# A change to a kernel

A Trainium2 kernel in raw Bass. Each change is traced through the code before it is run; then its result is given, and at the end why.

## The inputs

The reference program's inputs, by name, type and shape:

~~~text
L0_attn_x: float32 [2, 1024, 128]
L0_attn_ln_gamma: float32 [128]
L0_attn_ln_beta: float32 [128]
L0_attn_w_qkv: float32 [128, 3072]
L0_attn_w_out: float32 [1024, 128]
L0_ffn_switch_w: float32 [128, 8]
L0_ffn_switch_b: float32 [8]
L0_ffn_w1: float32 [8, 128, 512]
L0_ffn_b1: float32 [8, 512]
L0_ffn_w2: float32 [8, 512, 128]
L0_ffn_b2: float32 [8, 128]
L1_attn_Wq: float32 [128, 128]
L1_attn_bq: float32 [128]
L1_attn_Wk: float32 [128, 128]
L1_attn_bk: float32 [128]
L1_attn_Wv: float32 [128, 128]
L1_attn_bv: float32 [128]
L1_attn_Wo: float32 [128, 128]
L1_attn_bo: float32 [128]
L1_ffn_W_r: float32 [128, 128]
L1_ffn_W_k: float32 [128, 128]
L1_ffn_W_v: float32 [128, 128]
L1_ffn_mu_r: float32 [128]
L1_ffn_mu_k: float32 [128]
~~~

## The kernel

This version passes the check below. Parts that the changes do not touch are left out, as marked.

~~~python
from contextlib import ExitStack
import numpy as np
import concourse.bass as bass
from concourse import mybir
P = 128
B, N, D = 2, 1024, 128
T = B * N // P
TB = N // P
H0, DH0 = 16, 64
PAIRS = B * H0 // 2
HP = H0 // 2
SLOTS = 2 * TB
E, F = 8, 512
FC = F // P
H1, DH1, WIN = 16, 8, 32
HG = 4
EPS = 1e-5
STAGE = "all"
ALU = mybir.AluOpType
ACT = mybir.ActivationFunctionType
AX = mybir.AxisListType
F32 = mybir.dt.float32
F32R = mybir.dt.float32r
def spread(ap, shape):
    return ap.rearrange("p (n o) -> p n o", o=1).broadcast_to(shape)
class Core:
    def __init__(self, nc, stack):
        self.nc, self.stack = nc, stack
        self.x = self.sb("residual", [P, T, D], F32)
        self.xT = self.sb("normed_T", [P, B * N], F32)
        self.ident = self.sb("ident", [P, P], F32)
    def sb(self, name, shape, dt):
        return self.stack.enter_context(self.nc.sbuf_tensor(name, shape, dt))
    def sem(self, name):
        return self.stack.enter_context(self.nc.semaphore(name))
def normalize(nc, core, tag, first_load=None, affine=None):
    LOADS = 4
    rounds = 2 if affine else 1
    with ExitStack() as st:
        sb = lambda n, s: st.enter_context(nc.sbuf_tensor(f"{tag}_{n}", s, F32))
# ... lines 41 to 45 left out
        tp = [st.enter_context(nc.psum_tensor(f"{tag}_tp{i}", [P, 512], F32)) for i in range(4)]
# ... lines 47 to 55 left out
        TL = T // LOADS
        with nc.Block() as block:
            if first_load is not None:
                @block.sync
                def _(sp):
                    rows = first_load.rearrange("b (t p) d -> p (b t) d", p=P)
                    for i in range(LOADS):
                        sp.dma_start(core.x[:, i * TL:(i + 1) * TL, :], rows[:, i * TL:(i + 1) * TL, :]).then_inc(x_loaded[i], 16)
                    for i, v in enumerate(affine):
                        sp.dma_start(gb[:, i:i + 1], v.rearrange("(d o) -> d o", o=1)).then_inc(affine_loaded, 16)
                @block.gpsimd
                def _(pool):
                    nc.gpsimd.memset(core.ident[:], 0.0).then_inc(ident_ready, 1)
                    pool.wait_ge(ident_ready, 1)
                    nc.gpsimd.affine_select(out=core.ident[:], in_=core.ident[:], compare_op=ALU.not_equal, fill=1.0,
                                            base=0, pattern=[[-1, P]], channel_multiplier=1).then_inc(ident_ready, 1)
# ... lines 72 to 74 left out
                def step(ins):
                    steps[0] += 1
                    ins.then_inc(dve_step, 1)
                    dve.wait_ge(dve_step, steps[0])
# ... lines 79 to 102 left out
            def _(pe):
                if first_load is not None:
                    pe.wait_ge(ident_ready, 2)
                for t in range(T):
                    if t % 4 == 0:
                        pe.wait_ge(xn_ready, t // 4 + 1)
                    ins = nc.tensor.transpose(tp[t // 4][:, t % 4 * P:(t % 4 + 1) * P], xn[:, t, :], core.ident[:])
                    if t % 4 == 3:
                        ins.then_inc(xnT_ready, 1)
            @block.scalar
            def _(act):
# ... lines 114 to 118 left out
                for i in range(T // 4):
# ... lines 120 to 123 left out
                    else:
                        nc.scalar.activation(dst, tp[i][:], ACT.Copy).then_inc(copied, 1)
def rotary_attention(nc, core, rope, w_qkv, w_out):
    with ExitStack() as st:
        sb = lambda n, s, dt=F32: st.enter_context(nc.sbuf_tensor(f"a0_{n}", s, dt))
        ps = lambda n, s: st.enter_context(nc.psum_tensor(f"a0_{n}", s, F32))
# ... lines 130 to 142 left out
        probs_T = [sb(f"probs_T{i}", [P, 2, TB, 256]) for i in range(2)]
# ... lines 144 to 148 left out
        rden_b = sb("rden_b", [P, 256])
        attn_T = sb("attn_T", [P, 256])
        score_ps = [ps(f"score{i}", [P, N]) for i in range(2)]
        tr_ps = [ps(f"tr{i}", [P, 512]) for i in range(2)]
        out_ps = ps("out", [P, 512])
# ... lines 154 to 162 left out
        STACKED = [64, 128]
        scores_ready, negmax_ready, probs_ready = sem("scores_ready"), sem("negmax_ready"), sem("probs_ready")
        tr_ready = [sem("tr_lo_ready"), sem("tr_hi_ready")]
        tr_copied = [sem("tr_lo_copied"), sem("tr_hi_copied")]
        misc_ready, misc_free = sem("misc_ready"), sem("misc_free")
        pv_done, attn_ready, rden_ready, rden_col_ready = (sem(n) for n in ("pv_done", "attn_ready", "rden_ready", "rden_col_ready"))
        ITEM_SLOTS = [0, 1, 2, 3, 4, 5, 6, 7, 8, 9, 10, 11, 14, 15]
        ITEMS, FIRST_ITEMS = len(ITEM_SLOTS), 6
        ITEM = {s: FIRST_ITEMS + i for i, s in enumerate(ITEM_SLOTS)}
        LAST_ITEM = {2: FIRST_ITEMS, 3: FIRST_ITEMS + 1, 7: FIRST_ITEMS + 2}
        PAIRS2 = PAIRS // 2
        def unit(s):
            return 2 * (s // 4) + s % 4 // 2, s % 2
        def progress(it, par):
            return lambda m, c: it * (2 * m) + (par * m + c)
        LAST = lambda m, c: m * PAIRS + c
        BEFORE = lambda m, c: -m + c
        with nc.Block() as block:
            @block.sync
            def _(sp):
                def load_operands(col, row):
                    sp.dma_start(w_cur[:], w_qkv.rearrange("d (c n) -> d c n", c=3)[:, :, bass.ds(col, P)])\
                        .then_inc(operands_loaded, 16)
                    sp.dma_start(xn_cur[:], core.xT[:, bass.ds(row, N)]).then_inc(operands_loaded, 16)
                def swap_halves(i):
                    for r in range(4):
                        sp.dma_start(rot[i][32 * r:32 * r + 32, :], raw[i][32 * (r ^ 1):32 * (r ^ 1) + 32, :])\
                            .then_inc(swapped[i], 16)
                def stack_q(par):
                    for h in range(2):
                        rows = slice(64 * h, 64 * h + 64)
                        sp.dma_start(q_stack[par][h][0:64, :].bitcast(F32), hi[0][rows, :].bitcast(F32)).then_inc(stacked[0], 16)
                        sp.dma_start(q_stack[par][h][64:128, :].bitcast(F32), lo[0][rows, :].bitcast(F32)).then_inc(stacked[0], 16)
                def stack_k(par):
                    for h in range(2):
                        rows = slice(64 * h, 64 * h + 64)
                        for part, src in enumerate((hi[1], lo[1])):
                            for half in range(2):
                                sp.dma_start(k_stack[par][h][part][64 * half:64 * half + 64, :].bitcast(F32), src[rows, :].bitcast(F32))\
                                    .then_inc(stacked[1], 16)
                load_operands(0, 0)
                sp.dma_start(tables[:], rope.rearrange("t p n -> p t n")).then_inc(tables_loaded, 16)
                sp.wait_ge(misc_free, 2)
                swap_halves(0)
                sp.wait_ge(misc_free, 4)
                swap_halves(1)
                sp.wait_ge(misc_ready, FIRST_ITEMS)
# ... lines 210 to 214 left out
                with sp.Fori(0, PAIRS2) as it:
                    for par in range(2):
# ... lines 217 to 220 left out
                        for i, slot in ((0, 1), (1, 5)):
                            sp.wait_ge(misc_free, at(ITEMS, ITEM[slot] + 1))
                            sp.wait_ge(summed[i], at(1, 1))
                            swap_halves(i)
                        sp.wait_ge(lo_ready[0], at(1, 2))
                        stack_q(1 - par)
                        sp.wait_ge(misc_ready, at(ITEMS, ITEM[7] + 1))
                        sp.dma_start(wo_cur[:], w_out[bass.ds(wo_row, P), :]).then_inc(wo_loaded, 16)
                        sp.wait_ge(misc_ready, at(ITEMS, ITEM[9] + 1))
                        load_operands(next_col, next_row)
                        sp.wait_ge(lo_ready[1], at(1, 2))
# ... lines 232 to 236 left out
            def _(pool):
# ... lines 238 to 246 left out
                def spread_rden(at, grp):
                    pool.wait_ge(rden_col_ready, at(4, grp + 1))
                    nc.gpsimd.tensor_tensor(rden[:], spread(rden_col[:], [P, 4, 64]), ones[:], ALU.mult).then_inc(rden_ready, 1)
                def sums_and_rests(at, parts=(0, 1)):
                    for i in parts:
                        pool.wait_ge(rotated[i], at(2, 4))
                        nc.gpsimd.tensor_tensor(raw[i][:], raw[i][:], rot[i][:], ALU.add).then_inc(summed[i], 1)
                        pool.wait_ge(hi_ready[i], at(1, 2))
                        nc.gpsimd.tensor_tensor(lo[i][:], raw[i][:], hi[i][:].bitcast(F32), ALU.subtract)\
                            .then_inc(lo_ready[i], 1)
# ... lines 257 to 268 left out
            def _(pe):
                def project_T(i, half):
                    nc.tensor.matmul(misc_ps[:], w_cur[:, i, :], xn_cur[:, half * 512:half * 512 + 512],
                                     start=True, stop=True).then_inc(misc_ready, 1)
                def project_v(half):
                    for t in range(4):
                        last = nc.tensor.matmul(misc_ps[:, t * P:t * P + P], xn_cur[:, (4 * half + t) * P:(4 * half + t + 1) * P],
                                                w_cur[:, 2, :], start=True, stop=True)
                    last.then_inc(misc_ready, 1)
                def scores(s, par):
                    tile, h = unit(s)
                    for half in range(2):
                        cols = slice(half * 512, half * 512 + 512)
                        for part in range(2):
                            last = nc.tensor.matmul(score_ps[s % 2][:, cols], q_stack[par][h][:, tile * P:tile * P + P],
                                                    k_stack[par][h][part][:, cols], start=part == 0, stop=part == 1)
                    last.then_inc(scores_ready, 1)
                def transposes(s):
                    for k in range(TB):
                        last = nc.tensor.transpose(tr_ps[k // 4][:, k % 4 * P:k % 4 * P + P],
                                                   probs[s % 4][:, k * P:k * P + P], core.ident[:])
                        if k % 4 == 3:
                            last.then_inc(tr_ready[k // 4], 1)
                def slot(s, par, at, item, last=False):
                    if not last or s == 0:
# ... lines 294 to 301 left out
                    if not last or s == 0:
                        for i in range(2):
                            pe.wait_ge(tr_copied[i], at(SLOTS, s))
                        transposes(s - 1)
                    if s in item:
                        pe.wait_ge(misc_free, at(ITEMS, item[s]))
                        if s in (0, 1, 4, 5):
                            if s == 0:
# ... lines 310 to 319 left out
                        else:
                            pe.wait_ge(attn_ready, at(4, s // 4 + 1))
                            pe.wait_ge(wo_loaded, at(16, 16 if s > 7 else 0))
                            for q in range(2):
                                ins = nc.tensor.matmul(misc_ps[:, q * P:q * P + P], attn_T[:, q * P:q * P + P], wo_cur[:],
                                                       start=True, stop=True)
                            ins.then_inc(misc_ready, 1)
                    if not last or s < 5:
                        r, grp = (s - 5) % 4, (s - 5) // 4 % 2
                        if r == 0:
                            for i in range(2):
                                pe.wait_ge(tr_copied[i], at(SLOTS, s))
                            pe.wait_ge(attn_ready, at(4, s // 4 + 1))
                            if s == 5:
                                pe.wait_ge(misc_free, at(ITEMS, 0))
                        for k in (2 * r, 2 * r + 1):
                            for h in range(2):
# ... lines 337 to 342 left out
                for k in range(FIRST_ITEMS):
                    if k:
                        pe.wait_ge(misc_free, k)
                    if k < 4:
                        project_T(k // 2, k % 2)
# ... lines 348 to 364 left out
            def _(act):
                def copy_item(dst, width=512):
                    nc.scalar.activation(dst, misc_ps[:, 0:width], ACT.Copy).then_inc(misc_free, 1)
                def copy_tr(s, i):
                    tile, h = unit((s - 1) % SLOTS)
                    nc.scalar.activation(probs_T[(s - 1) // 4 % 2][:, h, 4 * i:4 * i + 4, tile % 2 * P:tile % 2 * P + P],
                                         tr_ps[i][:].rearrange("p (k q) -> p k q", k=4), ACT.Copy).then_inc(tr_copied[i], 1)
                def slot(s, par, at, item, last=False):
                    if not last:
# ... lines 374 to 376 left out
                    if not last or s == 0:
                        for i in range(2):
                            act.wait_ge(tr_ready[i], at(SLOTS, s + 1))
                            copy_tr(s, i)
                    if s in item and s % 4 != 3:
                        act.wait_ge(misc_ready, at(ITEMS, item[s] + 1))
                        if s in (0, 1, 4, 5):
                            i = s // 4
# ... lines 385 to 403 left out
            def _(dve):
                def row_max(s):
                    nc.vector.tensor_reduce(negmax[:, s:s + 1], score_ps[s % 2][:], axis=AX.X, op=ALU.max, negate=True)\
                        .then_inc(negmax_ready, 1)
                def rotate(i, j):
                    t = (raw, rot)[j][i]
                    nc.vector.tensor_tensor(t[:], t[:], tables[:, 2 * i + j, :], ALU.mult).then_inc(rotated[i], 1)
                def split(i):
                    nc.vector.tensor_copy(hi[i][:], raw[i][:]).then_inc(hi_ready[i], 1)
                def slot(s, par, at, batch, item, last=False):
# ... lines 414 to 420 left out
                    if s % 4 == 1:
                        dve.wait_ge(pv_done, at(4, s // 4 + 1))
                        dve.wait_ge(misc_free, at(ITEMS, item[s - 3] + 1 if s > 1 else FIRST_ITEMS - 1))
                        nc.vector.tensor_tensor(attn_T[:], out_ps[:, 0:256], rden_b[:], ALU.mult).then_inc(attn_ready, 1)
                    if s % 4 == 3:
                        dve.wait_ge(misc_ready, at(ITEMS, item[s] + 1))
                        rows = core.x[:, bass.ds(batch[s > 7] * TB + 2 * ((s // 4 + 2) % 4), 2), :]
                        nc.vector.tensor_tensor(rows, misc_ps[:, 0:256].rearrange("p (t d) -> p t d", t=2), rows, ALU.add)\
                            .then_inc(misc_free, 1)
                    if not last:
                        if s in (3, 7):
# ... lines 432 to 457 left out
def experts(nc, core, sw, sb_, w1, b1, w2, b2):
    with ExitStack() as st:
        sb = lambda n, s, dt=F32: st.enter_context(nc.sbuf_tensor(f"f0_{n}", s, dt))
        ps = lambda n, s: st.enter_context(nc.psum_tensor(f"f0_{n}", s, F32))
        sem = lambda n: core.sem(f"f0_{n}")
        TG = B * N // 512
# ... lines 464 to 487 left out
        with nc.Block() as block:
            @block.sync
            def _(sp):
                def load_expert(e, par):
                    sp.dma_start(w1_cur[par][:], w1.rearrange("e d f -> d e f")[:, bass.ds(e, 1), :].rearrange("d e f -> d (e f)"))\
                        .then_inc(weights_loaded, 16)
                    sp.dma_start(w2_cur[par][:], w2.rearrange("e (c p) d -> p (e c) d", p=P)[:, bass.ds(e * FC, FC), :])\
                        .then_inc(weights_loaded, 16)
# ... lines 496 to 508 left out
            def _(pool):
                nc.gpsimd.iota(iota[:], pattern=[[1, E]], base=-E, channel_multiplier=0, allow_small_or_imprecise_dtypes=True).then_inc(iota_ready, 1)
            @block.tensor
            def _(pe):
                def hidden_of(f, tg, par):
                    nc.tensor.matmul(h_ps[f][:], w1_cur[par][:, f * P:f * P + P], core.xT[:, tg * 512:tg * 512 + 512],
                                     start=True, stop=True).then_inc(h_ready, 1)
# ... lines 516 to 558 left out
            def _(act):
                def gelu(f, k, par):
                    nc.scalar.activation(hidden[k % 2][:, f, :], h_ps[f][:], ACT.Gelu_apprx_tanh,
                                         bias=b1_cur[par][:, f:f + 1]).then_inc(h_done, 1)
                def keep_b1(e, par):
                    nc.scalar.activation(b1_cur[par][:], b1_T[:, bass.ds(e * FC, FC)], ACT.Copy).then_inc(b1_kept, 1)
                act.wait_ge(b1_ready, 1)
                nc.scalar.activation(b1_T[:], bias_ps[:, 0:E * FC], ACT.Copy).then_inc(b1_copied, 1)
                act.wait_ge(shifted_ready, 1)
                nc.scalar.activation(expd[:], shifted[:], ACT.Exp).then_inc(expd_ready, 1)
                for i in range(T // 4):
                    act.wait_ge(gt_ready, i + 1)
                    nc.scalar.activation(gates_T[:, i * 512:i * 512 + 512], bias_ps[0:E, :], ACT.Copy).then_inc(gt_copied, 1)
                act.wait_ge(b1_copied, 1)
                keep_b1(0, 0)
# ... lines 574 to 588 left out
            def _(dve):
                steps = [0]
                def step(ins):
                    steps[0] += 1
                    ins.then_inc(dve_step, 1)
                    dve.wait_ge(dve_step, steps[0])
# ... lines 595 to 608 left out
                step(nc.vector.reciprocal(total[:], total[:]))
                nc.vector.tensor_tensor(gates[:], cand[:], spread(total[:], shape), ALU.mult).then_inc(gates_ready, 1)
                dve.wait_ge(gates_ready, 1)
                step(nc.vector.tensor_copy(gates_e[:].rearrange("p e t -> p t e"), gates[:]))
# ... lines 613 to 617 left out
                with dve.Fori(0, E // 2) as it:
                    for k in range(2 * TG):
                        dve.wait_ge(y_ready, it * (2 * TG) + (k + 1))
                        for t in range(4):
                            tile = k % TG * 4 + t
                            ins = nc.vector.scalar_tensor_tensor(
                                out=core.x[:, tile, :], in0=y_ps[k % 2][:, t * P:t * P + P],
                                scalar=gates_e[:, bass.ds(it * 2 + k // TG, 1), tile], in1=core.x[:, tile, :],
                                op0=ALU.mult, op1=ALU.add)
                        ins.then_inc(y_added, 1)
def block_attention(nc, core, consts, Wq, bq, Wk, bk, Wv, bv, Wo, bo):
    G = H1 // HG
    ITERS = B * G
    GR = TB // 2
    UNITS = GR * 2 * HG
    FIX = UNITS - 2 * HG
    VT = TB + GR - 1
    with ExitStack() as st:
        sb = lambda n, s, dt=F32: st.enter_context(nc.sbuf_tensor(f"a1_{n}", s, dt))
# ... lines 637 to 642 left out
        with ExitStack() as st2:
            sb2 = lambda n, s, dt=F32: st2.enter_context(nc.sbuf_tensor(f"a1p_{n}", s, dt))
            ps2 = lambda n, s: st2.enter_context(nc.psum_tensor(f"a1p_{n}_ps", s, F32))
# ... lines 646 to 655 left out
            high = [sb2(f"high{i}", [P, 512], F32R) for i in range(2)]
            pair_sum = sb2("pair_sum", [P, B, GR, D])
            w_ps, b_ps = ps2("w", [P, 512]), ps2("b", [P, 512])
            s_ps = [ps2(f"s{i}", [P, 512]) for i in range(2)]
# ... lines 660 to 665 left out
            STEPS = 2 * G * 4
            with nc.Block() as block:
# ... lines 668 to 685 left out
                def _(pool):
# ... lines 687 to 689 left out
                    for b in range(B):
                        pairs = v_all[:, b, 0:TB, :].rearrange("p (g o) d -> p g o d", o=2)
                        ins = nc.gpsimd.tensor_tensor(pair_sum[:, b], pairs[:, :, 0, :], pairs[:, :, 1, :], ALU.add)
                    ins.then_inc(pair_ready, 1)
                    pool.wait_ge(pair_ready, 1)
                    nc.gpsimd.tensor_copy(v_all[:, :, TB + GR - 2, :], pair_sum[:, :, GR - 1, :]).then_inc(sums_ready, 1)
                    for g in reversed(range(GR - 2)):
                        pool.wait_ge(sums_ready, GR - 2 - g)
                        nc.gpsimd.tensor_tensor(v_all[:, :, TB + g, :], v_all[:, :, TB + g + 1, :], pair_sum[:, :, g + 1, :], ALU.add)\
                            .then_inc(sums_ready, 1)
                @block.tensor
# ... lines 701 to 726 left out
                def _(act):
                    act.wait_ge(wT_ready, 1)
                    nc.scalar.activation(w_T[:].rearrange("p i d -> p (i d)"), w_ps[:], ACT.Copy).then_inc(wT_copied, 1)
                    act.wait_ge(b_copied, 1)
                    for k in range(STEPS):
                        i, g = k // (4 * G), k // 4 % G
                        act.wait_ge(proj_ready, k + 1)
                        if k >= 2:
                            act.wait_ge(stack_ready, k - 1)
                        nc.scalar.activation(full[k % 2][:], s_ps[k % 2][:], ACT.Identity, bias=b_col[:, k // 4:k // 4 + 1],
                                             scale=float(DH1) ** -0.5 if i == 0 else 1.0).then_inc(full_ready, 1)
                @block.vector
                def _(dve):
# ... lines 740 to 747 left out
                    cols = b_ps[:, 0:4 * G].rearrange("p (i o) -> p i o", o=2)[:, :, 0]
                    nc.vector.tensor_scalar(b_col[:, 0:G], cols[:, 0:G], float(DH1) ** -0.5, None, ALU.mult)
                    nc.vector.tensor_copy(b_col[:, G:2 * G], cols[:, G:2 * G]).then_inc(b_copied, 1)
                    nc.vector.tensor_tensor(core.x[:], core.x[:], bo_b[:].rearrange("p (o d) -> p o d", o=1).broadcast_to([P, T, D]), ALU.add)
                    for k in range(STEPS):
                        i, g, c = k // (4 * G), k // 4 % G, k % 4
                        dve.wait_ge(full_ready, k + 1)
                        nc.vector.tensor_scalar(high[k % 2][:], full[k % 2][:], part[:, 2 * i:2 * i + 1], None, ALU.mult).then_inc(high_ready, 1)
                        dve.wait_ge(high_ready, k + 1)
                        nc.vector.scalar_tensor_tensor(out=(q_all, k_all)[i][:, g, c * 512:c * 512 + 512], in0=full[k % 2][:],
                                                       scalar=part[:, 2 * i + 1:2 * i + 2], in1=high[k % 2][:].bitcast(F32),
                                                       op0=ALU.mult, op1=ALU.add).then_inc(stack_ready, 1)
                        if k % 8 == 7:
                            q = k // 8
                            dve.wait_ge(v_ready, q + 1)
                            nc.vector.tensor_tensor(v_all[:, q // 2, q % 2 * 4:q % 2 * 4 + 4, :], v_ps[q % 2][:].rearrange("p (t d) -> p t d", t=4),
                                                    bv_b[:].rearrange("p (o d) -> p o d", o=1).broadcast_to([P, 4, D]), ALU.add).then_inc(v_added, 1)
        q_cur = [sb(f"q_cur{i}", [P, HG, 2 * P], F32R) for i in range(2)]
        k_cur = [sb(f"k_cur{i}", [P, N], F32R) for i in range(2)]
        v_cur = [sb(f"v_cur{i}", [P, VT, HG, 32]) for i in range(2)]
        zeros = sb("zeros", [P, 132], F32R)
        probs = [sb(f"probs{i}", [P, N]) for i in range(4)]
        probs_T = [sb(f"probs_T{i}", [P, TB - 1 + i, HG, 256]) for i in range(2)]
        negmax, den = sb("negmax", [P, UNITS]), sb("den", [P, UNITS])
        later = sb("later", [P, UNITS])
        more_keys = sb("more_keys", [P, GR - 1])
        rden_col = sb("rden_col", [P, 2 * HG])
        rden = sb("rden", [P, 2 * HG, 32])
        ones = sb("rden_ones", [P, 2 * HG, 32])
        rden_b, attn_T = sb("rden_b", [P, 256]), sb("attn_T", [P, 256])
        ps = lambda n, s: st.enter_context(nc.psum_tensor(f"a1_{n}", s, F32))
        score_ps = [ps(f"score{i}", [P, N]) for i in range(2)]
        tr_ps = [ps(f"tr{i}", [P, 512]) for i in range(2)]
        out_ps, misc_ps = ps("out", [P, 512]), ps("misc", [P, 512])
        q_cleared, cleared, junk_cleared, v_copied = sem("q_cleared"), sem("cleared"), sem("junk_cleared"), sem("v_copied")
        q_loaded = [sem("even_q_loaded"), sem("odd_q_loaded")]
        k_loaded = [sem("even_k_loaded"), sem("odd_k_loaded")]
        scores_ready, masked, negmax_ready, probs_ready, later_kept = (sem(n) for n in ("scores_ready", "masked", "negmax_ready", "probs_ready", "later_kept"))
        tr_ready = [sem("tr_lo_ready"), sem("tr_hi_ready")]
        tr_copied = [sem("tr_lo_copied"), sem("tr_hi_copied")]
        pv_done, attn_ready, rden_ready, rden_col_ready, den_whole = (sem(n) for n in ("pv_done", "attn_ready", "rden_ready", "rden_col_ready", "den_whole"))
        misc_ready, misc_free = sem("misc_ready"), sem("misc_free")
        ITEMS = 2 * GR
        ITEM = {2 * HG * g + q: 2 * g + q - 3 for g in range(GR) for q in (3, 4)}
        LAST_ITEM = {3: 0, 4: 1, 2 * HG + 4: 2}
        UG = 2 * HG
        Q_LOADS = 16 * HG
        ITERS2 = ITERS // 2
        def unit(s):
            s %= UNITS
            return s // UG, s // HG % 2 + 2 * (s // UG), s % HG
        def tiles(grp):
            return 2 * grp + 2 + (grp < GR - 1)
        def hi_copies(s):
            return 1 + max(0, s - UG)
        def progress(it, par):
            return lambda m, c: it * (2 * m) + (par * m + c)
        LAST = lambda m, c: m * ITERS + c
        with nc.Block() as block:
            @block.sync
            def _(sp):
                flat_q, flat_k = (src[:].bitcast(F32).rearrange("p g n -> p (g n)") for src in (q_all, k_all))
                def load_q(col, grp):
                    for h in reversed(range(HG)):
                        rows = slice(32 * h, 32 * h + 32)
                        sp.dma_start(q_cur[grp % 2][rows, h, :].bitcast(F32), flat_q[rows, bass.ds(col, N)][:, 2 * P * grp:2 * P * (grp + 1)])\
                            .then_inc(q_loaded[grp % 2], 16)
                def load_k(col, par):
                    sp.dma_start(k_cur[par][:].bitcast(F32), flat_k[:, bass.ds(col, N)]).then_inc(k_loaded[par], 16)
                load_k(0, 0)
                sp.wait_ge(q_cleared, 1)
                load_q(0, 0)
                load_q(0, 1)
                with sp.Fori(0, ITERS2) as it:
                    for par in range(2):
                        n = it * 2 + par
                        col = sp.snap(n % G * (B * N) + n // G * N)
                        next_col = sp.snap((n + 1) % G * (B * N) + (n + 1) // G % B * N)
                        for grp in range(GR):
                            sp.wait_ge(scores_ready, it * (2 * UNITS) + (par * UNITS + UG * (grp + 1)))
                            if grp == 0:
                                load_k(next_col, 1 - par)
                            load_q(col if grp < GR - 2 else next_col, (grp + 2) % GR)
                for i in range(2):
                    sp.wait_ge(q_loaded[i], Q_LOADS * (ITERS * GR // 2 + 1))
                    sp.wait_ge(k_loaded[i], 16 * (ITERS2 + 1 - i))
            @block.gpsimd
            def _(pool):
                nc.gpsimd.memset(q_cur[0][:].bitcast(F32), 0.0)
                nc.gpsimd.memset(q_cur[1][:].bitcast(F32), 0.0).then_inc(q_cleared, 1)
                nc.gpsimd.memset(v_cur[0][:], 0.0)
                nc.gpsimd.memset(v_cur[1][:], 0.0)
                nc.gpsimd.memset(zeros[:].bitcast(F32), 0.0)
                for grp in range(GR - 1):
                    nc.gpsimd.memset(more_keys[:, grp:grp + 1], float(N - 2 * P * (grp + 1) - 1))
                nc.gpsimd.memset(ones[:], 1.0).then_inc(cleared, 1)
                pool.wait_ge(cleared, 1)
                def copy_v(g, b, par):
                    flat = v_all[:].rearrange("p b t d -> p (b t) d")
                    src = flat[:, bass.ds(b * VT, VT), bass.ds(g * HG * DH1, HG * DH1)].rearrange("p t (h d) -> p t h d", h=HG)
                    nc.gpsimd.tensor_copy(v_cur[par][:, :, :, 0:DH1], src).then_inc(v_copied, 1)
                def spread_rden(at, grp):
                    pool.wait_ge(rden_col_ready, at(GR, grp + 1))
                    nc.gpsimd.tensor_tensor(rden[:], spread(rden_col[:], [P, UG, 32]), ones[:], ALU.mult).then_inc(rden_ready, 1)
                copy_v(0, 0, 0)
                with pool.Fori(0, ITERS2) as it:
                    for par in range(2):
                        at = progress(it, par)
                        n = it * 2 + par + 1
                        next_g, next_b = pool.snap(n % G), pool.snap(n // G % B)
                        for s in range(FIX):
                            grp = unit(s)[0]
                            keys = 2 * P * (grp + 1)
                            pool.wait_ge(probs_ready, at(UNITS, s + 1))
                            shared = probs[s % 4][:, keys:keys + 1]
                            nc.gpsimd.tensor_tensor(later[:, s:s + 1], shared, more_keys[:, grp:grp + 1], ALU.mult).then_inc(later_kept, 1)
                            if s % UG == 0:
                                spread_rden(at, grp)
                            if s == UG + 2:
                                copy_v(next_g, next_b, 1 - par)
                        spread_rden(at, GR - 1)
                spread_rden(LAST, 0)
            @block.tensor
            def _(pe):
                def scores(s, par):
                    grp, tile, h = unit(s)
                    keys = 2 * P * (grp + 1)
                    runs = [(0, (tile + 1) * P, True), ((tile + 1) * P, keys + (2 if keys < N else 0), False)]
                    for lo, hi, real in runs:
                        while lo < hi:
                            end = min(hi, (lo // 512 + 1) * 512)
                            src = k_cur[par][:, lo:end] if real else zeros[:, 0:end - lo]
                            last = nc.tensor.matmul(score_ps[s % 2][:, lo:end], q_cur[grp % 2][:, h, tile % 2 * P:tile % 2 * P + P], src, start=True, stop=True)
                            lo = end
                    last.then_inc(scores_ready, 1)
                def slot(s, par, at, item, last=False):
                    if not last or s == 0:
                        pe.wait_ge(probs_ready, at(UNITS, s))
                    if not last:
                        if s == UNITS - 1:
                            pe.wait_ge(k_loaded[1 - par], it * 16 + 16 * (par + 1))
                            pe.wait_ge(q_loaded[0], at(Q_LOADS * GR // 2, Q_LOADS * (GR // 2 + 1)))
                            scores(0, 1 - par)
                        else:
                            if (s + 1) % UG == 0:
                                grp = (s + 1) // UG
                                pe.wait_ge(q_loaded[grp % 2], at(Q_LOADS * GR // 2, Q_LOADS * (grp // 2 + 1)))
                            scores(s + 1, par)
                    if not last or s == 0:
                        grp, tile, h = unit(s - 1)
                        n = tiles(grp)
                        pe.wait_ge(tr_copied[0], at(UNITS, s))
                        if n > 4:
                            pe.wait_ge(tr_copied[1], at(FIX, hi_copies(s - 1) if s else 0))
                        for k in range(n):
                            src = probs[(s - 1) % 4][:, k * P:k * P + P] if k < 2 * grp + 2 else \
                                probs[(s - 1) % 4][:, k * P:k * P + 1].broadcast_to([P, P])
                            ins = nc.tensor.transpose(tr_ps[k // 4][:, k % 4 * P:k % 4 * P + P], src, core.ident[:])
                            if k == 3 or (k == n - 1 and n < 4):
                                ins.then_inc(tr_ready[0], 1)
                            elif k == n - 1:
                                ins.then_inc(tr_ready[1], 1)
                    if s in item:
                        pe.wait_ge(misc_free, at(ITEMS, item[s]))
                        for q in range(2):
                            cols = slice(q * P, q * P + P)
                            if s % UG == 3:
                                if q == 0:
                                    pe.wait_ge(rden_ready, at(GR, s // UG + 1))
                                ins = nc.tensor.transpose(misc_ps[:, cols], rden[:, q * HG:(q + 1) * HG, :].rearrange("p h d -> p (h d)"), core.ident[:])
                            else:
                                if q == 0:
                                    pe.wait_ge(attn_ready, at(GR, s // UG + 1))
                                ins = nc.tensor.matmul(misc_ps[:, cols], attn_T[:, cols], wo_g[:].rearrange("p g d -> p (g d)")[:, wo_cols(s)], start=True, stop=True)
                        ins.then_inc(misc_ready, 1)
                    if not last or s < UG + 1:
                        grp, r = (s - UG - 1) // UG % GR, (s - 1) % UG
                        if r == 0:
                            pe.wait_ge(tr_copied[0], at(UNITS, s))
                            if tiles(grp) > 4:
                                pe.wait_ge(tr_copied[1], at(FIX, hi_copies(s - 1)))
                            pe.wait_ge(attn_ready, at(GR, s // UG + 1))
                            if s == UG + 1:
                                pe.wait_ge(v_copied, at(1, 1))
                        if r < tiles(grp):
                            for h in range(HG):
                                tile = r if r < 2 * grp + 2 else TB + grp
                                ins = nc.tensor.matmul(out_ps[32 * h:32 * h + 32, 0:256], v_cur[par if s > UG else 1 - par][:, tile, h, :],
                                                       probs_T[grp % 2][:, r, h, :], start=r == 0, stop=r == tiles(grp) - 1)
                            if r == tiles(grp) - 1:
                                ins.then_inc(pv_done, 1)
                pe.wait_ge(cleared, 1)
                pe.wait_ge(junk_cleared, 1)
                for h in range(HG):
                    ins = nc.tensor.matmul(out_ps[32 * h:32 * h + 32, 0:256], v_cur[1][:, 0, h, :], probs_T[1][:, 0, h, :], start=True, stop=True)
                ins.then_inc(pv_done, 1)
                pe.wait_ge(k_loaded[0], 16)
                pe.wait_ge(q_loaded[0], Q_LOADS)
                scores(0, 0)
                with pe.Fori(0, ITERS2) as it:
                    for par in range(2):
                        n = it * 2 + par
                        wo_cols = lambda s, n=n: bass.ds((n % G if s > 2 * UG else (n + G - 1) % G) * D, D)
                        for s in range(UNITS):
                            slot(s, par, progress(it, par), ITEM)
                wo_cols = lambda s: slice((G - 1) * D, G * D)
                for s in range(2 * UG):
                    slot(s, 0, LAST, LAST_ITEM, last=True)
            @block.scalar
            def _(act):
                def slot(s, at, item, last=False):
                    if not last:
                        grp, tile, h = unit(s)
                        keys = 2 * P * (grp + 1)
                        n = keys + (keys < N)
                        act.wait_ge(negmax_ready, at(UNITS, s + 1))
                        act.wait_ge(later_kept, at(FIX, min(max(s - 3, 0), FIX)))
                        nc.scalar.activation(probs[s % 4][:, 0:n], score_ps[s % 2][:, 0:n], ACT.Exp, bias=negmax[:, s:s + 1],
                                             accum_out=den[:, s:s + 1]).then_inc(probs_ready, 1)
                    if not last or s == 0:
                        grp, tile, h = unit(s - 1)
                        n = min(4, tiles(grp))
                        act.wait_ge(tr_ready[0], at(UNITS, s + 1))
                        nc.scalar.activation(probs_T[grp % 2][:, 0:n, h, tile % 2 * P:tile % 2 * P + P],
                                             tr_ps[0][:, 0:n * P].rearrange("p (k q) -> p k q", k=n), ACT.Copy).then_inc(tr_copied[0], 1)
                    if s in item and s % UG == 3:
                        act.wait_ge(misc_ready, at(ITEMS, item[s] + 1))
                        nc.scalar.activation(rden_b[:], misc_ps[:, 0:256], ACT.Copy).then_inc(misc_free, 1)
                act.wait_ge(junk_cleared, 1)
                with act.Fori(0, ITERS2) as it:
                    for par in range(2):
                        for s in range(UNITS):
                            slot(s, progress(it, par), ITEM)
                for s in range(2 * UG):
                    slot(s, LAST, LAST_ITEM, last=True)
            @block.vector
            def _(dve):
                def row_max(s, at):
                    grp, tile, h = unit(s)
                    keys = 2 * P * (grp + 1)
                    n = keys + (keys < N)
                    own = score_ps[s % 2][:, tile * P:tile * P + P]
                    nc.vector.tensor_tensor(own, own, block_mask[:], ALU.mult).then_inc(masked, 1)
                    dve.wait_ge(masked, at(UNITS, s + 1))
                    c = s % UNITS
                    nc.vector.tensor_reduce(negmax[:, c:c + 1], score_ps[s % 2][:, 0:n], axis=AX.X, op=ALU.max, negate=True).then_inc(negmax_ready, 1)
                def slot(s, at, batch, item, last=False):
                    if not last:
                        dve.wait_ge(scores_ready, at(UNITS, s + 2))
                        row_max(s + 1, at)
                    if s % UG == 1 and (not last or s == 1):
                        dve.wait_ge(probs_ready, at(UNITS, s if not last else 0))
                        dve.wait_ge(later_kept, at(FIX, s - 1))
                        c = (s - UG - 1) % UNITS
                        if c < FIX:
                            nc.vector.tensor_tensor(den[:, c:c + UG], den[:, c:c + UG], later[:, c:c + UG], ALU.add).then_inc(den_whole, 1)
                            dve.wait_ge(den_whole, at(GR - 1, c // UG + 1))
                        nc.vector.reciprocal(rden_col[:], den[:, c:c + UG]).then_inc(rden_col_ready, 1)
                    if s % UG == 1:
                        dve.wait_ge(pv_done, at(GR, s // UG + 1))
                        dve.wait_ge(misc_free, at(ITEMS, 2 * (s // UG) - 1 if s > 1 or last else 0))
                        nc.vector.tensor_tensor(attn_T[:], out_ps[:, 0:256], rden_b[:], ALU.mult).then_inc(attn_ready, 1)
                    if not last or s == 0:
                        grp, tile, h = unit(s - 1)
                        n = tiles(grp) - 4
                        if n > 0:
                            dve.wait_ge(tr_ready[1], at(FIX, hi_copies(s - 1) + 1 if s else 1))
                            nc.vector.tensor_copy(probs_T[grp % 2][:, 4:4 + n, h, tile % 2 * P:tile % 2 * P + P],
                                                  tr_ps[1][:, 0:n * P].rearrange("p (k q) -> p k q", k=n)).then_inc(tr_copied[1], 1)
                    if s in item and s % UG == 4:
                        dve.wait_ge(misc_ready, at(ITEMS, item[s] + 1))
                        rows = core.x[:, bass.ds(batch[s > 2 * UG] * TB + 2 * ((s // UG + 2) % GR), 2), :]
                        nc.vector.tensor_tensor(rows, misc_ps[:, 0:256].rearrange("p (t d) -> p t d", t=2), rows, ALU.add).then_inc(misc_free, 1)
                nc.vector.memset(probs[3][:], 0.0)
                nc.vector.memset(probs_T[1][:], 0.0)
                nc.vector.memset(den[:], 1.0)
                nc.vector.memset(rden_b[:], 0.0).then_inc(junk_cleared, 1)
                dve.wait_ge(junk_cleared, 1)
                dve.wait_ge(cleared, 1)
                dve.wait_ge(scores_ready, 1)
                row_max(0, lambda m, c: c)
                with dve.Fori(0, ITERS2) as it:
                    for par in range(2):
                        n = it * 2 + par
                        batch = ((n + ITERS - 1) // G % B, n // G % B)
                        for s in range(UNITS):
                            slot(s, progress(it, par), batch, ITEM)
                for s in range(2 * UG):
                    slot(s, LAST, (B - 1, 0), LAST_ITEM, last=True)
def channel_mix(nc, core, W_r, W_k, W_v, mu_r, mu_k, out):
    with ExitStack() as st:
        sb = lambda n, s: st.enter_context(nc.sbuf_tensor(f"f1_{n}", s, F32))
        ps = lambda n: st.enter_context(nc.psum_tensor(f"f1_{n}", [P, 512], F32))
        sem = lambda n: core.sem(f"f1_{n}")
        G = B * N // 512
        w_rows = sb("w_rows", [P, 3, D])
        w = sb("w", [P, 3, D])
        mu = sb("mu", [P, 2])
        rest = sb("rest", [P, 2])
        mixed = [sb("xr", [P, B, N]), sb("xk", [P, B, N])]
        k_relu = [sb(f"k_relu{i}", [P, 512]) for i in range(2)]
        k_sq = [sb(f"k_sq{i}", [P, 512]) for i in range(2)]
        gate = [sb(f"gate{i}", [P, 512]) for i in range(2)]
        prod = [sb(f"prod{i}", [P, 512]) for i in range(2)]
        k_ps, r_ps, v_ps = ([ps(f"{n}{i}") for i in range(2)] for n in "krv")
# ... lines 1053 to 1057 left out
        with nc.Block() as block:
            @block.sync
            def _(sp):
                for i, m in enumerate((W_r, W_k, W_v)):
                    sp.dma_start(w_rows[:, i, :], m).then_inc(loaded, 16)
                for i, m in enumerate((mu_r, mu_k)):
                    sp.dma_start(mu[:, i:i + 1], m.rearrange("(d o) -> d o", o=1)).then_inc(loaded, 16)
                rows = out.rearrange("b (t p) d -> p (b t) d", p=P)
                for g in range(G):
                    sp.wait_ge(x_done, g + 1)
                    sp.dma_start(rows[:, 4 * g:4 * g + 4, :], core.x[:, 4 * g:4 * g + 4, :]).then_inc(stored, 16)
                sp.wait_ge(stored, 16 * G)
# ... lines 1070 to 1097 left out
            def _(act):
                act.wait_ge(wT_ready, 1)
                nc.scalar.activation(w[:].rearrange("p i d -> p (i d)"), w_ps[:, 0:3 * D], ACT.Copy).then_inc(wT_copied, 1)
                for g in range(G):
                    act.wait_ge(k_ready, g + 1)
                    if g >= 2:
                        act.wait_ge(sq_done, g - 1)
                    nc.scalar.activation(k_relu[g % 2][:], k_ps[g % 2][:], ACT.Relu).then_inc(relu_done, 1)
                    act.wait_ge(r_ready, g + 1)
                    if g >= 2:
                        act.wait_ge(prod_done, g - 1)
                    nc.scalar.activation(gate[g % 2][:], r_ps[g % 2][:], ACT.Sigmoid).then_inc(gate_done, 1)
            @block.vector
            def _(dve):
                dve.wait_ge(loaded, 80)
                nc.vector.tensor_scalar(rest[:], mu[:], -1.0, 1.0, ALU.mult, ALU.add).then_inc(rest_ready, 1)
                dve.wait_ge(rest_ready, 1)
                xT = core.xT[:].rearrange("p (b n) -> p b n", b=B)
                for i in (1, 0):
                    nc.vector.tensor_scalar(mixed[i][:], xT, mu[:, i:i + 1], None, ALU.mult).then_inc(scaled, 1)
                for i in (1, 0):
                    dve.wait_ge(scaled, 2 - i)
                    nc.vector.scalar_tensor_tensor(out=mixed[i][:, :, 1:N], in0=xT[:, :, 0:N - 1], scalar=rest[:, i:i + 1],
                                                   in1=mixed[i][:, :, 1:N], op0=ALU.mult, op1=ALU.add).then_inc(mixed_ready, 1)
                for g in range(G + 1):
                    if g < G:
                        dve.wait_ge(relu_done, g + 1)
                        if g >= 2:
                            dve.wait_ge(v_ready, g - 1)
                        nc.vector.tensor_tensor(k_sq[g % 2][:], k_relu[g % 2][:], k_relu[g % 2][:], ALU.mult).then_inc(sq_done, 1)
                    if g:
                        dve.wait_ge(v_ready, g)
                        dve.wait_ge(gate_done, g)
                        p = prod[(g - 1) % 2]
                        nc.vector.tensor_tensor(p[:], v_ps[(g - 1) % 2][:], gate[(g - 1) % 2][:], ALU.mult).then_inc(prod_done, 1)
                        dve.wait_ge(prod_done, g)
                        rows = core.x[:, 4 * (g - 1):4 * g, :]
                        nc.vector.tensor_tensor(rows, rows, p[:].rearrange("p (t d) -> p t d", t=4), ALU.add).then_inc(x_done, 1)
def store_x(nc, core, out):
    stored = core.sem("stored")
    with nc.Block() as block:
        @block.sync
        def _(sp):
            sp.dma_start(out.rearrange("b (t p) d -> p (b t) d", p=P), core.x[:]).then_inc(stored, 16)
            sp.wait_ge(stored, 16)
def build(nc, a, c, out):
    with ExitStack() as stack:
        core = Core(nc, stack)
        normalize(nc, core, "n0", first_load=a["L0_attn_x"], affine=(a["L0_attn_ln_gamma"], a["L0_attn_ln_beta"]))
        rotary_attention(nc, core, c["rope"], a["L0_attn_w_qkv"], a["L0_attn_w_out"])
        if STAGE == "a0":
            return store_x(nc, core, out)
        normalize(nc, core, "n1")
        experts(nc, core, *(a[f"L0_ffn_{n}"] for n in ("switch_w", "switch_b", "w1", "b1", "w2", "b2")))
        if STAGE == "f0":
            return store_x(nc, core, out)
        normalize(nc, core, "n2")
        block_attention(nc, core, c, *(a[f"L1_attn_{n}"] for n in ("Wq", "bq", "Wk", "bk", "Wv", "bv", "Wo", "bo")))
        if STAGE == "a1":
            return store_x(nc, core, out)
        normalize(nc, core, "n3")
        channel_mix(nc, core, *(a[f"L1_ffn_{n}"] for n in ("W_r", "W_k", "W_v", "mu_r", "mu_k")), out)
def rope_tables():
    inv = (1.0 / np.float32(10000.0) ** (np.arange(0, DH0, 2, dtype=np.float32) / np.float32(DH0))).astype(np.float32)
    pos = np.maximum(np.arange(N) - 1, 0).astype(np.float32)
    ang = (pos[None, :] * inv[:, None]).astype(np.float32)
    cos, sin = np.tile(np.cos(ang), (4, 1)), np.tile(np.concatenate([-np.sin(ang), np.sin(ang)]), (2, 1))
    s = np.float32(DH0 ** -0.5)
    return np.stack([cos * s, sin * s, cos, sin]).astype(np.float32)
def part_signs():
    low = np.tile(np.repeat(np.array([[0, 0, 1, 1], [0, 1, 0, 1]]), DH1, axis=1), (1, HG))
    return np.stack([1 - 2 * low[0], low[0], 1 - 2 * low[1], low[1]], axis=1).astype(np.float32)
def block_mask():
    blk = np.arange(P) // WIN
    return (blk[:, None] >= blk[None, :]).astype(np.float32)
_INS = ['L0_attn_x', 'L0_attn_ln_gamma', 'L0_attn_ln_beta', 'L0_attn_w_qkv', 'L0_attn_w_out', 'L0_ffn_switch_w', 'L0_ffn_switch_b',
        'L0_ffn_w1', 'L0_ffn_b1', 'L0_ffn_w2', 'L0_ffn_b2', 'L1_attn_Wq', 'L1_attn_bq', 'L1_attn_Wk', 'L1_attn_bk', 'L1_attn_Wv',
        'L1_attn_bv', 'L1_attn_Wo', 'L1_attn_bo', 'L1_ffn_W_r', 'L1_ffn_W_k', 'L1_ffn_W_v', 'L1_ffn_mu_r', 'L1_ffn_mu_k']
def kernel(**inputs):
# ... lines 1177 to 1180 left out
    for name in _INS:
        arrays[f"in_{name}"] = np.ascontiguousarray(inputs[name])
        a[name] = nc.dram_tensor(f"in_{name}", arrays[f"in_{name}"].shape, F32, kind="ExternalInput").ap()
    for name, value in (("rope", rope_tables()), ("part", part_signs()), ("block_mask", block_mask())):
        arrays[f"const_{name}"] = value
        c[name] = nc.dram_tensor(f"const_{name}", value.shape, F32, kind="ExternalInput").ap()
    out = nc.dram_tensor("out", (B, N, D), F32, kind="ExternalOutput").ap()
    build(nc, a, c, out)
    return _run(nc, [arrays], core_ids=[0]).results[0]["out"]
~~~

## The check

Each version is built for the chip and then run in the instruction-level simulator with its race detector on. The run must end, and the outputs must be finite and agree with the reference within bounds. A version can fail by a data race, a semaphore race, a deadlock, NaN or inf, wrong values, a read of memory that it has not written, or a refusal by the build. The simulator fills memory that was never written with NaN and refuses most reads of bytes that still belong to an earlier tile.

## Change 1, to the kernel above

~~~diff
--- before.py
+++ after.py
@@ -800,6 +800,8 @@
             return 2 * grp + 2 + (grp < GR - 1)
         def hi_copies(s):
             return 1 + max(0, s - UG)
+        def act_copies_hi(grp, h):
+            return grp == GR - 1 and h % 2 == 1
         def progress(it, par):
             return lambda m, c: it * (2 * m) + (par * m + c)
         LAST = lambda m, c: m * ITERS + c
@@ -929,12 +931,14 @@
                             pe.wait_ge(attn_ready, at(GR, s // UG + 1))
                             if s == UG + 1:
                                 pe.wait_ge(v_copied, at(1, 1))
-                        if r < tiles(grp):
+                        n = tiles(grp)
+                        done = [r] if n < UG else [0, 1] if r == 0 else [r + 1]
+                        for k in [k for k in done if k < n]:
                             for h in range(HG):
-                                tile = r if r < 2 * grp + 2 else TB + grp
+                                tile = k if k < 2 * grp + 2 else TB + grp
                                 ins = nc.tensor.matmul(out_ps[32 * h:32 * h + 32, 0:256], v_cur[par if s > UG else 1 - par][:, tile, h, :],
-                                                       probs_T[grp % 2][:, r, h, :], start=r == 0, stop=r == tiles(grp) - 1)
-                            if r == tiles(grp) - 1:
+                                                       probs_T[grp % 2][:, k, h, :], start=k == 0, stop=k == n - 1)
+                            if k == n - 1:
                                 ins.then_inc(pv_done, 1)
                 pe.wait_ge(cleared, 1)
                 pe.wait_ge(junk_cleared, 1)
@@ -970,6 +974,11 @@
                         act.wait_ge(tr_ready[0], at(UNITS, s + 1))
                         nc.scalar.activation(probs_T[grp % 2][:, 0:n, h, tile % 2 * P:tile % 2 * P + P],
                                              tr_ps[0][:, 0:n * P].rearrange("p (k q) -> p k q", k=n), ACT.Copy).then_inc(tr_copied[0], 1)
+                        n = tiles(grp) - 4
+                        if act_copies_hi(grp, h):
+                            act.wait_ge(tr_ready[1], at(FIX, hi_copies(s - 1) + 1 if s else 1))
+                            nc.scalar.activation(probs_T[grp % 2][:, 4:4 + n, h, tile % 2 * P:tile % 2 * P + P],
+                                                 tr_ps[1][:, 0:n * P].rearrange("p (k q) -> p k q", k=n), ACT.Copy).then_inc(tr_copied[1], 1)
                     if s in item and s % UG == 3:
                         act.wait_ge(misc_ready, at(ITEMS, item[s] + 1))
                         nc.scalar.activation(rden_b[:], misc_ps[:, 0:256], ACT.Copy).then_inc(misc_free, 1)
@@ -1003,14 +1012,14 @@
                             nc.vector.tensor_tensor(den[:, c:c + UG], den[:, c:c + UG], later[:, c:c + UG], ALU.add).then_inc(den_whole, 1)
                             dve.wait_ge(den_whole, at(GR - 1, c // UG + 1))
                         nc.vector.reciprocal(rden_col[:], den[:, c:c + UG]).then_inc(rden_col_ready, 1)
-                    if s % UG == 1:
+                    if s % UG == 0:
                         dve.wait_ge(pv_done, at(GR, s // UG + 1))
-                        dve.wait_ge(misc_free, at(ITEMS, 2 * (s // UG) - 1 if s > 1 or last else 0))
+                        dve.wait_ge(misc_free, at(ITEMS, 2 * (s // UG) - 1 if s > 0 or last else 0))
                         nc.vector.tensor_tensor(attn_T[:], out_ps[:, 0:256], rden_b[:], ALU.mult).then_inc(attn_ready, 1)
                     if not last or s == 0:
                         grp, tile, h = unit(s - 1)
                         n = tiles(grp) - 4
-                        if n > 0:
+                        if n > 0 and not act_copies_hi(grp, h):
                             dve.wait_ge(tr_ready[1], at(FIX, hi_copies(s - 1) + 1 if s else 1))
                             nc.vector.tensor_copy(probs_T[grp % 2][:, 4:4 + n, h, tile % 2 * P:tile % 2 * P + P],
                                                   tr_ps[1][:, 0:n * P].rearrange("p (k q) -> p k q", k=n)).then_inc(tr_copied[1], 1)
~~~

### Trace

1. Hunks in order.
 - A helper `act_copies_hi(grp, h)` is true for group `GR - 1` with odd `h`.
 - PE: the PV matmuls of the 8-tile group now run k = 0,1 at r = 0, then k = r + 1. This touches `out_ps`, `v_cur`, `probs_T` and `pv_done`.
 - ACT: an added copy `tr_ps[1]` -> `probs_T[..][:, 4:4+n]`, waiting on `tr_ready[1]` and incrementing `tr_copied[1]`.
 - DVE: the `attn_T` product moves from `s % UG == 1` to `s % UG == 0`, with `s > 1` becoming `s > 0`.
 - DVE: the high copy is skipped where ACT does it.

2. Constants. G = 4, ITERS = 8, GR = 4, UG = 8, UNITS = 32 and FIX = 24. `tiles` gives 3, 5, 7, 8. ITEM maps 3,4,11,12,19,20,27,28 to 0..7.

3. Does the new PV order cover every k exactly once? Group 3 runs at slots 1..8 of the next trip, since `(s - UG - 1) // UG % GR` is 3 there. r = 0 gives k = 0,1; r = 1 gives 2; r = 6 gives 7; r = 7 gives [8], filtered by `k < n`. The increment under `if k == n - 1` fires once, at slot 7. Groups 0, 1 and 2 keep `[r]` and end at slots 11, 21 and 31. `start=k == 0` and `stop=k == n - 1` are right for both forms.

4. Is k = 1 readable at r = 0? The waits `tr_copied[0]` at 32n+1 and `tr_copied[1]` at 24n+1 precede the matmuls at slot 1. Together they cover every copy through unit 31, so all eight blocks are present. `v_cur[1 - par]` for s <= 8 was awaited at slot 9 of the trip before. In trip 0 it is the zeroed `v_cur[1]`, behind `cleared`.

5. `pv_done` against the moved product. The junk matmuls give 1. Slot 7 gives 2, slot 11 gives 3, slot 21 gives 4 and slot 31 gives 5. DVE waits `at(GR, s // UG + 1)`: slot 0 needs 1, slot 8 needs 2, slot 16 needs 3, slot 24 needs 4, and the next slot 0 needs 5. Each is met by an earlier PE slot. Without the PV hunk, group 3 would have ended at slot 8; ending at slot 7 makes slot 8 comfortable. The Trainium skill's TensorE page states that matmuls complete in program order, so the increment on the last one covers the rest.

6. Is `rden_b` the right group at the earlier place? The reciprocals at slots 1, 9, 17, 25 have c = 24, 0, 8, 16. The copies to `rden_b` come at slots 3, 11, 19, 27, for groups 3, 0, 1, 2. The products at 8, 16, 24 and the next 0 take groups 3, 0, 1, 2. `misc_free` waits are 8n+1, 8n+3, 8n+5, and 8n at slot 0. These match items 0, 2, 4 and the whole previous trip, item 6 included.

7. Could `rden_b` be overwritten during the product? ACT writes it at slot 3 or 11 after `misc_ready`. PE reaches that only after its r == 0 wait on `attn_ready` at slots 1 and 9, values 4n+1 and 4n+2, which the products at slots 0 and 8 supply. The same wait keeps PE from restarting `out_ps`.

8. Could `attn_T` be overwritten while being projected? The projection runs at slots 4, 12, 20, 28, and DVE itself waits `misc_ready` for that item in the same-numbered slot. The write four slots later is behind it. The projection at slot 12 waits `attn_ready` 4n+2, the slot 8 product, and `rows` there still names group 3.

9. First trip. Slot 0 waits `pv_done` 1 and `misc_free` 0. It reads `out_ps` from the junk matmuls, whose operands are zeroed, and `rden_b` is memset and awaited through `junk_cleared`. No unwritten bytes are read.

10. The ACT copy's count. `tr_ready[1]` gains 24 a trip: slot 0 is the first, and unit u from 8 is number u - 6. Unit 25 at slot 26 is number 19; `hi_copies(25) + 1` is 19. Unit 31 at the next slot 0 is number 1 of that trip, matching the `else 1`. In LAST, s = 0 waits 193, which PE's last slot 0 supplies. ACT and DVE partition on the same predicate, so 24 copies a trip remain.

11. Do two incrementers make `tr_copied[1]` ambiguous? PE writes `tr_ps[1]` only after `tr_copied[1]` reaches `hi_copies(s - 1)`, meaning every earlier high copy is done. Only then does the next `tr_ready[1]` arrive. So DVE's unit 24, ACT's 25 and DVE's 26 are chained through PE, and no wait has two unordered suppliers. The same chain keeps the two engines off `tr_ps[1]` together, which matters because the Trainium skill's PSUM page counts read against read in one bank as a collision.

12. Operand legality and overlap of the ACT copy. It reads fp32 PSUM, 512 columns, and writes SBUF `probs_T[1]` blocks 4:8, inside that buffer's 8 blocks. The lo copy beside it writes blocks 0:4 and n is recomputed after it. In trip 0 DVE memset this buffer; ACT starts behind `junk_cleared`. Earlier PV reads of `probs_T[1]` by group 1 end at slot 21 on PE, before slot 25's transposes. Group 1's next copies follow PE's slot 9 transposes, after the slot 7 reads.

13. Is there a cycle of waits? ACT slot s waits for PE's transposes of unit s - 1, which need DVE's copy from slot s - 1 or ACT's own earlier one. DVE in slot s - 1 needs only scores from PE slot s - 1. DVE slot 0 needs PE slot 31. DVE slot 8 needs PE slot 7 and ACT slot 3, which traces to the Pool spread at s = 0 and DVE slot 1. Slot 16 traces likewise to DVE slot 9. All point backward.

14. `copy_v` at Pool s = 10 writes `v_cur[1 - par]` after `probs_ready` 11. That implies PE's scores at slot 9, past the slot 7 reads.

15. Tail. DVE LAST products: s = 0 needs `pv_done` 33 and `misc_free` 63; s = 8 needs 34 and 65. PE's last slots 1..7 finish group 3 for 34, and LAST item 0 gives 65. PE's slot 12 then sees `attn_ready` 34.

16. Forecast: no fault found. The riskiest new access is ACT's read of `tr_ps[1]` beside DVE's copies, closed by `pe.wait_ge(tr_copied[1], at(FIX, hi_copies(s - 1) if s else 0))`. The version is expected to pass.

Verdict before the run: it passes the check (chance of passing: 94 in 100).

### Result

The version passed the check.

## Why change 1 passed

A near version failed with a data race:

~~~text
PsumBankConflict: PSUM bank conflict (core 0): DVE READ(a1_out) and the earlier PE WRITE(a1_out) both use PSUM bank 6, partitions 0-31, and nothing orders them: the earlier instruction is PE instruction #5438 and engine DVE is only synchronized with PE instructions through #5434.
Prior Instruction I-4518 :  PE Matmult out=[dt.float32@a1_out_set+256:[[512, 32], [1, 256]]] in=[dt.float32@a1_probs_T1_set+1024:[[8192, 128], [1, 256]], dt.float32@a1_v_cur1_set+128:[[1408, 128], [1, 32]]] start_tensor_calc=False stop_tensor_calc=False tile_size=(128, 32) tile_position=(0, 0) 
[cut]
~~~

From that version to this one (the hunks that bear on the fault; one other is left out):

~~~diff
--- before.py
+++ after.py
@@ -930,13 +929,15 @@
                             if tiles(grp) > 4:
                                 pe.wait_ge(tr_copied[1], at(FIX, hi_copies(s - 1)))
-                            pe.wait_ge(attn_ready, at(GR, s // UG))
+                            pe.wait_ge(attn_ready, at(GR, s // UG + 1))
                             if s == UG + 1:
                                 pe.wait_ge(v_copied, at(1, 1))
-                        if r < tiles(grp):
+                        n = tiles(grp)
+                        done = [r] if n < UG else [0, 1] if r == 0 else [r + 1]
+                        for k in [k for k in done if k < n]:
                             for h in range(HG):
-                                tile = r if r < 2 * grp + 2 else TB + grp
-                                ins = nc.tensor.matmul(out_ps[32 * h:32 * h + 32, 256 * (grp % 2):256 * (grp % 2) + 256], v_cur[par if s > UG else 1 - par][:, tile, h, :],
-                                                       probs_T[grp % 2][:, r, h, :], start=r == 0, stop=r == tiles(grp) - 1)
-                            if r == tiles(grp) - 1:
+                                tile = k if k < 2 * grp + 2 else TB + grp
+                                ins = nc.tensor.matmul(out_ps[32 * h:32 * h + 32, 0:256], v_cur[par if s > UG else 1 - par][:, tile, h, :],
+                                                       probs_T[grp % 2][:, k, h, :], start=k == 0, stop=k == n - 1)
+                            if k == n - 1:
                                 ins.then_inc(pv_done, 1)
                 pe.wait_ge(cleared, 1)
@@ -1012,9 +1013,8 @@
                             dve.wait_ge(den_whole, at(GR - 1, c // UG + 1))
                         nc.vector.reciprocal(rden_col[:], den[:, c:c + UG]).then_inc(rden_col_ready, 1)
-                    if s % UG == 2:
-                        half = 256 * (s // UG % 2)
+                    if s % UG == 0:
                         dve.wait_ge(pv_done, at(GR, s // UG + 1))
-                        dve.wait_ge(misc_free, at(ITEMS, 2 * (s // UG) - 1 if s > 2 or last else 0))
-                        nc.vector.tensor_tensor(attn_T[:], out_ps[:, half:half + 256], rden_b[:], ALU.mult).then_inc(attn_ready, 1)
+                        dve.wait_ge(misc_free, at(ITEMS, 2 * (s // UG) - 1 if s > 0 or last else 0))
+                        nc.vector.tensor_tensor(attn_T[:], out_ps[:, 0:256], rden_b[:], ALU.mult).then_inc(attn_ready, 1)
                     if not last or s == 0:
                         grp, tile, h = unit(s - 1)
~~~

The easiest place to break is `out_ps`: PE's PV matmuls write the bank that DVE reads for `attn_T`. Two lines order them. `dve.wait_ge(pv_done, at(GR, s // UG + 1))` holds the product until a group is complete. At r == 0, `pe.wait_ge(attn_ready, at(GR, s // UG + 1))` holds the next group until that product is done: at slot 17 it asks 4n+3, supplied by the slot 16 product.

The near version put alternate groups in alternate halves, `256 * (grp % 2)`, and relaxed the PE wait to `at(GR, s // UG)`. At slot 17 it asked only 4n+2, so group 1 could write columns 256:512 while DVE, in slot 18, read group 0's 0:256. The message's write is at `a1_out_set+256`, with `a1_probs_T1_set+1024` (k = 1, h = 0): an odd group. The DVE read's columns are cut off; likely it is the even half, in slot 18, or in slot 2 against group 3. The message reports bank 6, partitions 0-31, PE #5438, with DVE synchronized only through #5434.

The rule comes from the message, and the Trainium skill's PSUM page agrees: within a 32-partition quadrant a bank is guarded whole, so disjoint columns still collide. Taking group 3's k = 0 and 1 together ends it at slot 7, so the slot 8 product has its input early while the full wait stays.

The trace in hindsight. The forecast was right. Steps 5 and 7 decided it: the `pv_done` counts, and "The same wait keeps PE from restarting `out_ps`". Step 16 named `tr_ps[1]` as riskiest; steps 10 and 11 close that too.

Step 13 is false in "DVE in slot s - 1 needs only scores from PE slot s - 1". DVE also waits `tr_ready[1]` in slots with a high copy of its own, `pv_done` and `misc_free` at `s % UG == 0`, `probs_ready` and `later_kept` at `s % UG == 1`, and `misc_ready` at `s % UG == 4`. The same step follows the `s % UG == 0` waits, and all supplies still point backward.

The pass settles the checker's view of the two suppliers of `tr_copied[1]` and of the wait cycle; the chip was not run.

To carry over. When a change splits one PSUM bank into column halves and relaxes the wait between a matmul writer and a Vector reader, check the order by whole bank and quadrant, and count whether the writer's wait still includes the pending read.
